# A change to a kernel

A Trainium2 kernel in raw Bass. Each change is traced through the code before it is run; then its result is given, and at the end why.

## The inputs

From the reference program:

~~~python
kernel_name = 'mk_seq_postln_d1_jaxref_r8_cc7ee3'
~~~

The reference program's inputs, by name, type and shape:

~~~text
L0_attn_x: float32 [4, 1024, 128]
L0_attn_Wq: float32 [128, 128]
L0_attn_bq: float32 [128]
L0_attn_Wk: float32 [128, 128]
L0_attn_bk: float32 [128]
L0_attn_Wv: float32 [128, 128]
L0_attn_bv: float32 [128]
L0_attn_Wo: float32 [128, 128]
L0_attn_bo: float32 [128]
L0_attn_phase_modulators: float32 [16, 16]
L0_attn_interference_weights: float32 [16]
L0_ffn_router_w: float32 [128, 9]
L0_ffn_router_b: float32 [9]
L0_ffn_w1: float32 [8, 128, 512]
L0_ffn_w2: float32 [8, 512, 128]
~~~

## The kernel

This version passes the check below. Parts that the changes do not touch are left out, as marked.

~~~python
from contextlib import ExitStack
import numpy as np
import concourse.bass as bass
from concourse import mybir
FP32 = mybir.dt.float32
I32 = mybir.dt.int32
ALU = mybir.AluOpType
ACT = mybir.ActivationFunctionType
AX = mybir.AxisListType
P = 128
B, S, E = 4, 1024, 128
H, D, W = 16, 8, 16
NE, F, NR = 8, 512, 9
KT = S // P
HALF = 512
NH = B * H
VC = 32
G = 4
QG = S // G
NCH = 2 * W
CK = KT // 2
SLOTS = 4
GT = 4
NG = B * S // (GT * P)
FC = F // P
SCALE = 1.0 / np.sqrt(D)
KERR = 2.7e-18 * 1000000.0
EPS = 1e-5
SAFE_SCORE = 9000.0
SAFE_PRODUCT = SAFE_SCORE / (SCALE * D)
MAGIC = 1.5 * 2.0 ** 23
TWO_PI = (6.28125, 0.0019352436065673828, 6.357301884918343e-08)
PI = 3.1415925
RSQRT_SEED = float(0x5F3759DF)
SP_FULLS, SP_FREES = KT + 2, KT + 1
def build(nc, x, wq, bq, wk, bk, wv, bv, wo, bo, pm, iw, rw, rb, w1, w2, out):
    qt_dram = nc.dram_tensor("qt_scratch", (B, P, S), FP32, kind="Internal").ap()
    kt_dram = nc.dram_tensor("kt_scratch", (B, P, S), FP32, kind="Internal").ap()
    v_dram = nc.dram_tensor("v_scratch", (B, P, KT, E), FP32, kind="Internal").ap()
    att_dram = nc.dram_tensor("att_scratch", (B * S // P, P, E), FP32, kind="Internal").ap()
    x_tiles = x.rearrange("b (t p) e -> (b t) p e", p=P)
    out_tiles = out.rearrange("b (t p) e -> (b t) p e", p=P)
    ctx = ExitStack()
    with ctx:
        def sb(name, shape, dt=FP32):
            return ctx.enter_context(nc.sbuf_tensor(name, shape, dt))
        def ps(name, shape):
            return ctx.enter_context(nc.psum_tensor(name, shape, FP32))
        def sem(name):
            return ctx.enter_context(nc.semaphore(name))
# ... lines 51 to 80 left out
        tr = ps("tr", [P, 2, HALF])
# ... lines 82 to 87 left out
        def apart(engine):
            engine.nop(nofuse=True)
        scale_step = sem("scale_step")
        sine_ready = sem("sine_ready")
        x_loaded = sem("x_loaded")
        xT_ready, xT_made = sem("xT_ready"), sem("xT_made")
        q_mm, k_mm, v_mm = sem("q_mm"), sem("k_mm"), sem("v_mm")
        q_made, k_made, v_made = sem("q_made"), sem("k_made"), sem("v_made")
        peak_made = sem("peak_made")
        qkv_stored = sem("qkv_stored")
        peak_rows, peak_step = sem("peak_rows"), sem("peak_step")
        xa = scores[:, 0, 0, :].rearrange("p (t e) -> p t e", e=E)
        xT = scores[:, 0, 1, :]
        CONST_DMAS = 12
        def sync_setup(sp):
            def everywhere(ap, n):
                return ap.rearrange("(o n) -> o n", o=1).to_broadcast([P, n])
            loads = [(wq_sb[:, :], wq), (wk_sb[:, :], wk), (wv_sb[:, :], wv), (wo_sb[:, :], wo),
                     (bq_sb[:, :], bq.rearrange("(p o) -> p o", o=1)),
                     (bk_sb[:, :], bk.rearrange("(p o) -> p o", o=1)),
                     (bv_sb[:, :], everywhere(bv, E)), (bo_sb[:, :], everywhere(bo, E)),
                     (rw_sb[:, :], rw), (rb_sb[:, :], everywhere(rb, NR)),
                     (pm_sb[:, :], everywhere(pm.rearrange("w h -> (w h)"), W * H)),
                     (wl_weight[:, :], everywhere(iw, W))]
            for dst, src in loads:
                sp.dma_start(dst, src).then_inc(consts_loaded, 16)
            with sp.Fori(0, B) as b:
                sp.wait_ge(xT_ready, b)
                sp.dma_start(xa, x_tiles[bass.ds(b * KT, KT)].rearrange("t p e -> p t e")).then_inc(x_loaded, 16)
                sp.wait_ge(q_made, b + 1)
                sp.dma_start(qt_dram[bass.ds(b, 1)].rearrange("o p s -> p (o s)"), qt[:, :]).then_inc(qkv_stored, 16)
                sp.wait_ge(k_made, b + 1)
                sp.dma_start(kt_dram[bass.ds(b, 1)].rearrange("o p s -> p (o s)"), kt_[:, :]).then_inc(qkv_stored, 16)
                sp.wait_ge(v_made, b + 1)
                sp.dma_start(v_dram[bass.ds(b, 1)].rearrange("o p t e -> p (o t) e"), vv[:, :, :]).then_inc(qkv_stored, 16)
        def pool_setup(pool):
            nc.gpsimd.memset(ident[:, :], 1.0)
            nc.gpsimd.memset(headmask[:, :], 1.0)
            for e in range(NR):
                nc.gpsimd.memset(rank[:, e:e + 1], float(NR - e))
            nc.gpsimd.memset(vh[:, :, :], 0.0).then_inc(mask_zeroed, 1)
            pool.wait_ge(mask_zeroed, 1)
            nc.gpsimd.memset(vh[:, :, D:D + 1], 1.0)
            nc.gpsimd.affine_select(out=ident[:, :], in_=ident[:, :], compare_op=ALU.is_equal, fill=0.0,
                                    base=0, pattern=[[-1, P]], channel_multiplier=1)
            nc.gpsimd.affine_select(out=headmask[:, :], in_=headmask[:, :], compare_op=ALU.is_ge, fill=0.0,
                                    base=0, pattern=[[-D, H]], channel_multiplier=1).then_inc(mask_zeroed, 1)
            pool.wait_ge(mask_zeroed, 2)
            nc.gpsimd.affine_select(out=headmask[:, :], in_=headmask[:, :], compare_op=ALU.is_ge, fill=0.0,
                                    base=D - 1, pattern=[[D, H]], channel_multiplier=-1).then_inc(consts_made, 1)
        def scalar_setup(act):
            act.wait_ge(scale_step, 5)
            nc.scalar.activation(trig[:, :], trig[:, :], ACT.Sin, scale=0.5).then_inc(sine_ready, 1)
            act.wait_ge(consts_loaded, 16 * CONST_DMAS)
            act.preload_act_table(ACT.Exp)
            with act.Fori(0, B) as b:
                act.wait_ge(q_mm, b + 1)
                act.wait_ge(qkv_stored, 48 * b)
                act.wait_ge(peak_made, b)
                nc.scalar.activation(qt[:, :], sc[:, 1, :], ACT.Identity, bias=bq_sb[:, 0:1]).then_inc(q_made, 1)
                act.wait_ge(k_mm, b + 1)
                nc.scalar.activation(kt_[:, :], sc[:, 0, :], ACT.Identity, bias=bk_sb[:, 0:1]).then_inc(k_made, 1)
        def tensor_setup(pe):
            pe.wait_ge(consts_made, 1)
            pe.wait_ge(consts_loaded, 16 * CONST_DMAS)
            with pe.Fori(0, B) as b:
                pe.wait_ge(x_loaded, 16 * (b + 1))
                pe.wait_ge(k_made, b)
                for t in range(KT):
                    last = nc.tensor.transpose(sc[:, 0, t * P:(t + 1) * P], xa[:, t, :], ident[:, :])
                last.then_inc(xT_ready, 1)
                pe.wait_ge(xT_made, b + 1)
                pe.wait_ge(q_made, b)
                for half in range(2):
                    cols = slice(half * HALF, (half + 1) * HALF)
                    last = nc.tensor.matmul(sc[:, 1, cols], wq_sb[:, :], xT[:, cols], start=True, stop=True)
                last.then_inc(q_mm, 1)
                for half in range(2):
                    cols = slice(half * HALF, (half + 1) * HALF)
                    last = nc.tensor.matmul(sc[:, 0, cols], wk_sb[:, :], xT[:, cols], start=True, stop=True)
                last.then_inc(k_mm, 1)
                pe.wait_ge(v_made, b)
                for t in range(KT):
                    last = nc.tensor.matmul(tr[:, t // 4, (t % 4) * P:(t % 4 + 1) * P], xT[:, t * P:(t + 1) * P],
                                            wv_sb[:, :], start=True, stop=True)
                last.then_inc(v_mm, 1)
            pe.wait_ge(peak_step, 1)
            for i in range(2):
                last = nc.tensor.matmul(pv[0:1, 0, i * P:(i + 1) * P], peak[:, i:i + 1], ident[:, :],
                                        start=True, stop=True)
            last.then_inc(peak_rows, 1)
        def vector_setup(dve):
# ... lines 180 to 191 left out
            nc.vector.tensor_tensor(pm_sb[:, :], trig[:, :], trig[:, :], ALU.mult).then_inc(scale_step, 1)
            dve.wait_ge(scale_step, 6)
            nc.vector.tensor_scalar(trig[:, :], pm_sb[:, :], -2.0, 1.0, ALU.mult, ALU.add).then_inc(scale_step, 1)
            dve.wait_ge(scale_step, 7)
            nc.vector.tensor_tensor(pm_sb[:, :], trig[:, :], trig[:, :], ALU.mult).then_inc(scale_step, 1)
            dve.wait_ge(scale_step, 8)
            nc.vector.tensor_scalar(scales[:, :], pm_sb[:, :], SCALE, None, ALU.mult).then_inc(scale_step, 1)
            with dve.Fori(0, B) as b:
                dve.wait_ge(xT_ready, b + 1)
                dve.wait_ge(v_mm, b)
                nc.vector.tensor_copy(xT, sc[:, 0, :]).then_inc(xT_made, 1)
                dve.wait_ge(v_mm, b + 1)
                dve.wait_ge(qkv_stored, 48 * b)
                nc.vector.tensor_tensor(vv[:, :, :], tr[:, :, :].rearrange("p a (t e) -> p (a t) e", e=E),
                                        bv_sb[:, :].rearrange("p (o e) -> p o e", o=1).to_broadcast([P, KT, E]),
                                        ALU.add).then_inc(v_made, 1)
                dve.wait_ge(q_made, b + 1)
                nc.vector.tensor_reduce(peak[:, bass.ds(b, 1)], qt[:, :], axis=AX.X, op=ALU.max,
                                        apply_absolute_value=True)
                dve.wait_ge(k_made, b + 1)
                nc.vector.tensor_reduce(peak[:, bass.ds(b + B, 1)], kt_[:, :], axis=AX.X, op=ALU.max,
                                        apply_absolute_value=True).then_inc(peak_made, 1)
            dve.wait_ge(peak_made, B)
            nc.vector.tensor_reduce(recip[:, 0, 0:2], peak[:, :].rearrange("p (i b) -> p i b", b=B), axis=AX.X, op=ALU.max).then_inc(peak_made, 1)
            dve.wait_ge(peak_made, B + 1)
            nc.vector.tensor_copy(peak[:, 0:2], recip[:, 0, 0:2]).then_inc(peak_step, 1)
            dve.wait_ge(peak_rows, 1)
            nc.vector.tensor_reduce(peak_row[:, :], pv[0:1, 0, 0:2 * P].rearrange("p (i q) -> p i q", q=P), axis=AX.X,
                                    op=ALU.max).then_inc(peak_step, 1)
            dve.wait_ge(peak_step, 2)
            nc.vector.tensor_tensor(product[:, :], peak_row[:, 0:1], peak_row[:, 1:2], ALU.mult).then_inc(peak_step, 1)
            dve.wait_ge(peak_step, 3)
            nc.vector.tensor_scalar(flag[:, :], product[:, :], SAFE_PRODUCT, None, ALU.is_lt).then_inc(flag_ready, 1)
        qk_loaded, v_loaded = sem("qk_loaded"), sem("v_loaded")
        att_made, att_stored = sem("att_made"), sem("att_stored")
        def load_qk(sp, b):
            sp.dma_start(qt[:, :], qt_dram[bass.ds(b, 1)].rearrange("o p s -> p (o s)")).then_inc(qk_loaded, 16)
            sp.dma_start(kt_[:, :], kt_dram[bass.ds(b, 1)].rearrange("o p s -> p (o s)")).then_inc(qk_loaded, 16)
        def load_v(sp, b):
            sp.dma_start(vv[:, :, :], v_dram[bass.ds(b, 1)].rearrange("o p t e -> p (o t) e")).then_inc(v_loaded, 16)
        def store_att(sp, b):
            for hb in range(2):
                dst = att_dram[bass.ds(b * KT, KT)].rearrange("(g two) p e -> two p g e", two=2)[hb]
                sp.dma_start(dst, att[:, hb * G:(hb + 1) * G, :]).then_inc(att_stored, 16)
        km_ready = sem("km_ready")
        sc_full = sem("sc_full")
        sc_free = sem("sc_free")
        colmax_ready = sem("colmax_ready")
        diff_ready = sem("diff_ready")
        probs_ready = sem("probs_ready")
        slot_free = sem("slot_free")
        vh_ready = sem("vh_ready")
        pv_read = sem("pv_read")
        tr_full, tr_read = sem("tr_full"), sem("tr_read")
        norm_step = sem("norm_step")
        def sync_main(sp):
            load_qk(sp, 0)
            load_v(sp, 0)
            with sp.Fori(1, B) as b:
                sp.wait_ge(sc_full, SP_FULLS * H * b)
                load_qk(sp, b)
                sp.wait_ge(vh_ready, H * b)
                load_v(sp, b)
                sp.wait_ge(att_made, H * b)
                store_att(sp, b - 1)
            sp.wait_ge(att_made, H * B)
            store_att(sp, B - 1)
        def pool_main(pool):
            pool.sem_inc(slot_free, SLOTS)
            with pool.Fori(0, NH) as n:
                pool.wait_ge(v_loaded, 16 * (n // H + 1))
                pool.wait_ge(slot_free, NCH * n + SLOTS)
                nc.gpsimd.tensor_copy(vh[:, :, 0:D], vv[:, :, bass.ds((n % H) * D, D)]).then_inc(vh_ready, 1)
        def scalar_main(act):
# ... lines 266 to 268 left out
            with act.Fori(0, NH) as n:
                with act.Fori(0, 4) as quad:
                    for i in range(8):
                        w, half = i // 2, i % 2
                        chunk = NCH * n + 8 * quad + i
                        if i < 2:
                            act.wait_ge(diff_ready, KT * n + CK * (half + 1))
                        if half == 0:
                            act.reg_load(scale, scale_bits[:, bass.ds((4 * quad + w) * H + n % H, 1)])
                        act.wait_ge(slot_free, chunk + 1)
                        apart(act)
                        nc.scalar.activation(ring[:, i % SLOTS, :],
                                             scores[:, bass.ds(n % 2, 1), half * CK:(half + 1) * CK, :].rearrange("p o k s -> p (o k s)"),
                                             ACT.Exp, scale=scale).then_inc(probs_ready, 1)
        def score_tile(pe, m, k, first=False):
            if k == 0:
# ... lines 285 to 287 left out
            elif k == 1:
                if not first:
                    pe.wait_ge(diff_ready, KT * m)
            else:
                pe.wait_ge(sc_free, SP_FREES * m + k - 1)
            for half in range(2):
# ... lines 294 to 296 left out
        def transpose_colmax(pe, m):
            pe.wait_ge(colmax_ready, m + 1)
            for t in range(KT):
                last = nc.tensor.transpose(sc[:, 0, t * P:(t + 1) * P], colmax[:, t * P:(t + 1) * P], ident[:, :])
            last.then_inc(sc_full, 1)
        def broadcast_rowmax(pe, m):
            pe.wait_ge(sc_free, SP_FREES * (m + 1))
            for t in range(KT):
                last = nc.tensor.matmul(sc[:, 1, t * P:(t + 1) * P], rowmax[:, t:t + 1].to_broadcast([P, P]),
                                        ident[:, :], start=True, stop=True)
            last.then_inc(sc_full, 1)
        def weigh_values(pe, n, w):
            bank, cols = (w // 2) % 2, slice((w % 2) * QG, (w % 2 + 1) * QG)
            if w == 0:
                pe.wait_ge(vh_ready, n + 1)
            for half in range(2):
                i = 2 * w + half
                pe.wait_ge(probs_ready, NCH * n + i + 1)
                for k in range(CK):
                    for g in range(G):
                        col = k * S + g * QG
                        last = nc.tensor.matmul(pv[g * VC:(g + 1) * VC, bank, cols], vh[:, half * CK + k, :],
                                                ring[:, i % SLOTS, col:col + QG],
                                                start=(half == 0 and k == 0), stop=(half == 1 and k == CK - 1))
                last.then_inc(slot_free, 1)
        def transpose_numer(pe, n, quad):
            pe.wait_ge(tr_read, 4 * n + quad)
            for pair in range(2):
                pe.wait_ge(pv_read, 8 * n + 2 * quad + pair + 1)
                for blk in range(4):
                    last = nc.tensor.transpose(tr[:, pair, blk * P:(blk + 1) * P],
                                               numer[:, pair, blk * P:(blk + 1) * P], ident[:, :])
            last.then_inc(tr_full, 1)
        def head_products(pe, n, nxt):
            for quad in range(4):
                if quad == 3 and nxt is not None:
                    transpose_colmax(pe, nxt)
                for wi in range(4):
                    if quad < 2 and nxt is not None:
                        score_tile(pe, nxt, 4 * quad + wi)
                    weigh_values(pe, n, 4 * quad + wi)
                    if quad == 3 and wi == 0 and nxt is not None:
                        broadcast_rowmax(pe, nxt)
                transpose_numer(pe, n, quad)
        def tensor_main(pe):
            pe.wait_ge(qk_loaded, 32)
# ... lines 343 to 349 left out
        def mask_keys(dve, m, first=False):
            if not first:
                dve.wait_ge(sc_full, SP_FULLS * m - 2)
            dve.wait_ge(qk_loaded, 32 * (m // H + 1) if not first else 32)
            nc.vector.tensor_scalar(km[:, :], kt_[:, :], headmask[:, bass.ds(m % H, 1)], None, ALU.mult).then_inc(km_ready, 1)
        def copy_scores(dve, m, k):
            dve.wait_ge(sc_full, SP_FULLS * m + k + 1)
            nc.vector.tensor_copy(scores[:, bass.ds(m % 2, 1), k, :].rearrange("p o s -> p (o s)"), sc[:, k % 2, :]).then_inc(sc_free, 1)
# ... lines 358 to 365 left out
        def row_max(dve, m):
            dve.wait_ge(sc_full, SP_FULLS * m + KT + 1)
            nc.vector.tensor_reduce(rowmax[:, :], sc[:, 0, :].rearrange("p (t k) -> p t k", k=P), axis=AX.X,
                                    op=ALU.max).then_inc(sc_free, 1)
        def subtract_max(dve, m, k):
            if k == 0:
                dve.wait_ge(sc_full, SP_FULLS * (m + 1))
            tile_ = scores[:, bass.ds(m % 2, 1), k, :].rearrange("p o s -> p (o s)")
            nc.vector.tensor_tensor(tile_, tile_, sc[:, 1, :], ALU.subtract).then_inc(diff_ready, 1)
        def copy_numer(dve, n, quad, pair):
            dve.wait_ge(slot_free, SLOTS + NCH * n + 8 * quad + 4 * (pair + 1))
            dve.wait_ge(tr_full, 4 * n + quad)
            nc.vector.tensor_copy(numer[:, pair, :], pv[:, pair, :]).then_inc(pv_read, 1)
        def normalise(dve, n, quad):
            dve.wait_ge(tr_full, 4 * n + quad + 1)
            blocks = tr[:, :, :].rearrange("p a (m c) -> p (a m) c", c=VC)
            nc.vector.reciprocal(recip[:, :, :].rearrange("p w t -> p (w t)"),
                                 blocks[:, :, D]).then_inc(norm_step, 1)
            dve.wait_ge(norm_step, 8 * n + 2 * quad + 1)
            nc.vector.tensor_tensor(coef[:, :, :], recip[:, :, :],
                                    wl_weight[:, 4 * quad:4 * quad + 4].rearrange("p (w o) -> p w o", o=1).to_broadcast([P, 4, 8]),
                                    ALU.mult).then_inc(norm_step, 1)
            dve.wait_ge(norm_step, 8 * n + 2 * quad + 2)
            nc.vector.tensor_tensor(parts[:, 4 * quad:4 * quad + 4, :, :].rearrange("p w t d -> p (w t) d"), blocks[:, :, 0:D],
                                    coef[:, :, :].rearrange("p w (t o) -> p (w t) o", o=1).to_broadcast([P, 32, D]),
                                    ALU.mult).then_inc(tr_read, 1)
        def sum_wavelengths(dve, n):
            dve.wait_ge(tr_read, 4 * (n + 1))
            dve.wait_ge(att_stored, 32 * (n // H))
            nc.vector.tensor_reduce(att[:, :, bass.ds((n % H) * D, D)], parts[:, :, :, :].rearrange("p w t d -> p t d w"),
                                    axis=AX.X, op=ALU.add).then_inc(att_made, 1)
        def vector_head(dve, n, nxt):
            if nxt is not None:
                mask_keys(dve, nxt)
                dve.wait_ge(probs_ready, NCH * n)
            for quad in range(4):
                for wi in range(4):
                    if nxt is not None:
                        if quad < 2:
                            copy_scores(dve, nxt, 4 * quad + wi)
                        elif quad == 2:
                            column_max(dve, nxt, wi)
                        elif wi == 0:
                            row_max(dve, nxt)
                        else:
                            for k in range(3 * (wi - 1), min(3 * wi, KT)):
                                subtract_max(dve, nxt, k)
                    if wi % 2 == 1:
                        copy_numer(dve, n, quad, wi // 2)
                normalise(dve, n, quad)
            sum_wavelengths(dve, n)
        def vector_main(dve):
# ... lines 418 to 427 left out
            vector_head(dve, NH - 1, None)
        gen_masked, gen_scores, gen_read = sem("gen_masked"), sem("gen_scores"), sem("gen_read")
        gen_step = sem("gen_step")
        gen_sine, gen_exp = sem("gen_sine"), sem("gen_exp")
        gen_angle, gen_shifted = sem("gen_angle"), sem("gen_shifted")
        gen_weighed = sem("gen_weighed")
        gen_tr, gen_tr_read, gen_pv = sem("gen_tr"), sem("gen_tr_read"), sem("gen_pv")
        g_raw, g_s, g_x, g_n, g_t, g_c = (scores[:, 0, i, :] for i in range(6))
        g_acc = scores[:, 0, 6, :]
        g_pT = scores[:, 0, 7, :]
        g_p = scores[:, 1, 0, :]
        g_max, g_neg, g_z, g_coef = (colmax[:, i:i + 1] for i in range(4))
        GEN_STEPS = 11
        def sync_general(sp):
            with sp.Fori(0, B) as b:
                sp.wait_ge(att_made, H * KT * b)
                load_qk(sp, b)
                load_v(sp, b)
                sp.wait_ge(att_made, H * KT * (b + 1))
                store_att(sp, b)
        def tensor_general(pe):
            with pe.Fori(0, NH) as n:
                with pe.Fori(0, KT) as t:
                    j = n * KT + t
                    pe.wait_ge(gen_masked, j + 1)
                    for half in range(2):
                        cols = slice(half * HALF, (half + 1) * HALF)
                        last = nc.tensor.matmul(sc[:, 0, cols], km[:, 0:P], kt_[:, cols], start=True, stop=True)
                    last.then_inc(gen_scores, 1)
                    pe.wait_ge(gen_weighed, 2 * W * (j + 1))
                    for k in range(KT):
                        last = nc.tensor.transpose(sc[:, 1, k * P:(k + 1) * P], g_acc[:, k * P:(k + 1) * P], ident[:, :])
                    last.then_inc(gen_tr, 1)
                    pe.wait_ge(gen_tr_read, j + 1)
                    for k in range(KT):
                        last = nc.tensor.matmul(pv[:, 0, 0:D], g_pT[:, k * P:(k + 1) * P],
                                                vv[:, k, bass.ds((n % H) * D, D)], start=(k == 0), stop=(k == KT - 1))
                    last.then_inc(gen_pv, 1)
# ... lines 466 to 470 left out
                    act.wait_ge(gen_shifted, j * W + w + 1)
                    nc.scalar.activation(g_p, g_t, ACT.Exp, bias=g_neg, accum_out=g_z).then_inc(gen_exp, 1)
        def vector_general(dve):
            with dve.Fori(0, NH) as n:
                with dve.Fori(0, KT) as t:
                    j = n * KT + t
                    dve.wait_ge(qk_loaded, 32 * (n // H + 1))
                    dve.wait_ge(v_loaded, 16 * (n // H + 1))
                    dve.wait_ge(gen_scores, j)
                    nc.vector.tensor_scalar(km[:, 0:P], qt[:, bass.ds(t * P, P)], headmask[:, bass.ds(n % H, 1)], None,
                                            ALU.mult).then_inc(gen_masked, 1)
                    dve.wait_ge(gen_scores, j + 1)
                    nc.vector.tensor_copy(g_raw, sc[:, 0, :])
                    dve.wait_ge(gen_tr, j)
                    nc.vector.memset(g_acc, 0.0).then_inc(gen_read, 1)
                    with dve.Fori(0, W) as w:
                        dve.wait_ge(gen_read, j + 1)
                        i = j * W + w
                        done = i * GEN_STEPS
                        nc.vector.tensor_scalar(g_s, g_raw, scales[:, bass.ds(w * H + n % H, 1)], None, ALU.mult).then_inc(gen_step, 1)
                        dve.wait_ge(gen_step, done + 1)
                        nc.vector.scalar_tensor_tensor(g_x, g_s, KERR, g_s, ALU.mult, ALU.mult).then_inc(gen_step, 1)
# ... lines 493 to 511 left out
                        dve.wait_ge(gen_exp, i + 1)
                        nc.vector.reciprocal(g_max, g_z).then_inc(gen_step, 1)
                        dve.wait_ge(gen_step, done + 11)
                        nc.vector.tensor_tensor(g_coef, g_max, wl_weight[:, bass.ds(w, 1)], ALU.mult).then_inc(gen_weighed, 1)
                        dve.wait_ge(gen_weighed, 2 * i + 1)
                        nc.vector.scalar_tensor_tensor(g_acc, g_p, g_coef, g_acc, ALU.mult, ALU.add).then_inc(gen_weighed, 1)
                        dve.wait_ge(gen_weighed, 2 * i + 2)
                        apart(dve)
                    dve.wait_ge(gen_tr, j + 1)
                    nc.vector.tensor_copy(g_pT, sc[:, 1, :]).then_inc(gen_tr_read, 1)
                    dve.wait_ge(gen_pv, j + 1)
                    dve.wait_ge(att_stored, 32 * (n // H))
                    nc.vector.tensor_copy(att[:, bass.ds((t % 2) * G + t // 2, 1), bass.ds((n % H) * D, D)].rearrange("p o d -> p (o d)"),
                                          pv[:, 0, 0:D]).then_inc(att_made, 1)
        weights = ring[:, :, :].rearrange("p s c -> p (s c)")
        w1_sb = weights[:, 0:NE * F].rearrange("p (e f) -> p e f", f=F)
        w2_sb = weights[:, NE * F:2 * NE * F].rearrange("p (e c d) -> p e c d", e=NE, d=E)
        pool_area = scores[:, :, :, :].rearrange("p a k s -> p (a k s)")
        def area(i, n=1):
            return pool_area[:, i * HALF:(i + n) * HALF]
        tiles = lambda a: a.rearrange("p (t e) -> p t e", e=E)
        xg, ag, aT, z, x1, x1T, z2, yo = (area(i) for i in range(8))
        hT = area(8, 2 * FC).rearrange("p (a c t) -> p a c t", a=2, t=HALF)
        stats = area(16)[:, 0:GT * 6].rearrange("p (t s) -> p t s", s=6)
        mv = area(17)[:, 0:GT * 2].rearrange("p (t s) -> p t s", s=2)
# ... lines 537 to 542 left out
        ff_attT, ff_attT_made = sem("ff_attT"), sem("ff_attT_made")
        ff_y, ff_x1, ff_x1T, ff_x1T_made = sem("ff_y"), sem("ff_x1"), sem("ff_x1T"), sem("ff_x1T_made")
        ff_logits, ff_logits_made, ff_exp = sem("ff_logits"), sem("ff_logits_made"), sem("ff_exp")
        ff_hidden, ff_gelu = sem("ff_hidden"), sem("ff_gelu")
        ff_expert, ff_added = sem("ff_expert"), sem("ff_added")
        ff_step = sem("ff_step")
        ff_out, ff_stored = sem("ff_out"), sem("ff_stored")
        def sync_ff(sp):
            sp.wait_ge(att_stored, 32 * B)
            sp.dma_start(w1_sb, w1.rearrange("e d f -> d e f")).then_inc(ff_weights, 16)
            sp.dma_start(w2_sb.rearrange("p e c d -> p (e c) d"), w2.rearrange("e (c p) d -> p (e c) d", p=P)).then_inc(ff_weights, 16)
            with sp.Fori(0, NG) as g:
                sp.wait_ge(ff_x1, g)
                sp.dma_start(tiles(xg), x_tiles[bass.ds(g * GT, GT)].rearrange("t p e -> p t e")).then_inc(ff_in, 16)
                sp.dma_start(tiles(ag), att_dram[bass.ds(g * GT, GT)].rearrange("t p e -> p t e")).then_inc(ff_in, 16)
                sp.wait_ge(ff_out, g + 1)
                sp.dma_start(out_tiles[bass.ds(g * GT, GT)].rearrange("t p e -> p t e"), tiles(yo)).then_inc(ff_stored, 16)
            sp.wait_ge(ff_stored, 16 * NG)
        def hidden(pe, g, e):
            for c in range(FC):
                i = e * FC + c
                if i < 4:
                    pe.wait_ge(ff_gelu, NE * FC * g)
                else:
                    pe.wait_ge(ff_gelu, NE * FC * g + i - 3)
                nc.tensor.matmul(sc[:, (i // 2) % 2, (i % 2) * HALF:(i % 2 + 1) * HALF], w1_sb[:, e, c * P:(c + 1) * P], x1T,
                                 start=True, stop=True).then_inc(ff_hidden, 1)
        def expert_out(pe, g, e):
            pe.wait_ge(ff_gelu, NE * FC * g + (e + 1) * FC)
            pe.wait_ge(ff_added, NE * g + e - 1 if e >= 1 else NE * g)
            for t in range(GT):
                for c in range(FC):
                    last = nc.tensor.matmul(tr[:, e % 2, t * P:(t + 1) * P], hT[:, e % 2, c, t * P:(t + 1) * P], w2_sb[:, e, c, :],
                                            start=(c == 0), stop=(c == FC - 1))
            last.then_inc(ff_expert, 1)
        def tensor_ff(pe):
            pe.wait_ge(ff_weights, 32)
            with pe.Fori(0, NG) as g:
                pe.wait_ge(ff_in, 32 * (g + 1))
                for t in range(GT):
                    last = nc.tensor.transpose(pv[:, 0, t * P:(t + 1) * P], tiles(ag)[:, t, :], ident[:, :])
                last.then_inc(ff_attT, 1)
                pe.wait_ge(ff_attT_made, g + 1)
                for t in range(GT):
                    last = nc.tensor.matmul(pv[:, 1, t * P:(t + 1) * P], aT[:, t * P:(t + 1) * P], wo_sb[:, :], start=True, stop=True)
                last.then_inc(ff_y, 1)
                pe.wait_ge(ff_x1, g + 1)
                for t in range(GT):
                    last = nc.tensor.transpose(pv[:, 0, t * P:(t + 1) * P], tiles(x1)[:, t, :], ident[:, :])
                last.then_inc(ff_x1T, 1)
                pe.wait_ge(ff_x1T_made, g + 1)
                for t in range(GT):
                    last = nc.tensor.matmul(pv[:, 1, t * NR:(t + 1) * NR], x1T[:, t * P:(t + 1) * P], rw_sb[:, :], start=True, stop=True)
                last.then_inc(ff_logits, 1)
                hidden(pe, g, 0)
                for e in range(NE):
                    if e + 1 < NE:
                        hidden(pe, g, e + 1)
                    expert_out(pe, g, e)
        def scalar_ff(act):
            with act.Fori(0, NG) as g:
                act.wait_ge(ff_logits_made, g + 1)
                nc.scalar.activation(ex, lg, ACT.Exp).then_inc(ff_exp, 1)
                for i in range(NE * FC):
                    act.wait_ge(ff_hidden, NE * FC * g + i + 1)
                    if i // FC >= 2 and i % FC == 0:
                        act.wait_ge(ff_expert, NE * g + i // FC - 1)
                    elif i % FC == 0:
                        act.wait_ge(ff_expert, NE * g)
                    nc.scalar.activation(hT[:, (i // FC) % 2, i % FC, :], sc[:, (i // 2) % 2, (i % 2) * HALF:(i % 2 + 1) * HALF],
                                         ACT.Gelu).then_inc(ff_gelu, 1)
        def vector_ff(dve):
            steps = [0]
            def body(g, total):
                def then(ins):
                    ins.then_inc(ff_step, 1)
                    steps[0] += 1
                    dve.wait_ge(ff_step, total * g + steps[0])
                def layer_norm(src, dst, signal):
                    for t in range(GT):
                        last = nc.vector.bn_stats(stats[:, t, :], tiles(src)[:, t, :])
                    then(last)
                    apart(dve)
                    for t in range(GT):
                        last = nc.vector.bn_aggr(mv[:, t, :], stats[:, t, :])
                    then(last)
                    then(nc.vector.tensor_scalar(var_, mv[:, :, 1], EPS, None, ALU.add))
                    then(nc.vector.tensor_scalar(y_.bitcast(I32), var_.bitcast(I32), -0.5, RSQRT_SEED, ALU.mult, ALU.add))
                    for _ in range(4):
                        then(nc.vector.tensor_tensor(t_, y_, y_, ALU.mult))
                        then(nc.vector.scalar_tensor_tensor(t_, t_, -0.5, var_, ALU.mult, ALU.mult))
                        then(nc.vector.scalar_tensor_tensor(y_, t_, 1.5, y_, ALU.add, ALU.mult))
                    for t in range(GT):
                        last = nc.vector.tensor_scalar(tiles(dst)[:, t, :], tiles(src)[:, t, :], mv[:, t, 0:1], y_[:, t:t + 1],
                                                       ALU.subtract, ALU.mult)
                    last.then_inc(signal, 1)
                def wide(a):
                    return a.rearrange("p (t o) -> p t o", o=1).to_broadcast([P, GT, NR])
                def pick(dst, src):
                    then(nc.vector.tensor_reduce(m4, src, axis=AX.X, op=ALU.max))
                    then(nc.vector.tensor_tensor(eq, src, wide(m4), ALU.is_equal))
                    then(nc.vector.tensor_tensor(eq, eq, rank[:, :].rearrange("p (o r) -> p o r", o=1).to_broadcast([P, GT, NR]), ALU.mult))
                    then(nc.vector.tensor_reduce(m4, eq, axis=AX.X, op=ALU.max))
                    then(nc.vector.tensor_tensor(dst, eq, wide(m4), ALU.is_equal))
# ... lines 647 to 651 left out
                then(nc.vector.tensor_tensor(z, z, pv[:, 1, :], ALU.add))
                layer_norm(z, x1, ff_x1)
                dve.wait_ge(ff_x1T, g + 1)
                nc.vector.tensor_copy(x1T, pv[:, 0, :]).then_inc(ff_x1T_made, 1)
# ... lines 656 to 666 left out
                pick(oh2, lg)
                then(nc.vector.tensor_tensor(oh, oh, oh2, ALU.add))
                then(nc.vector.tensor_tensor(gates, oh, pr, ALU.mult))
                for t in range(GT):
                    last = nc.vector.scalar_tensor_tensor(tiles(z2)[:, t, :], tiles(x1)[:, t, :], gates[:, t, NE:NE + 1],
                                                          tiles(x1)[:, t, :], ALU.mult, ALU.add)
                then(last)
                for e in range(NE):
                    dve.wait_ge(ff_expert, NE * g + e + 1)
                    if e:
                        dve.wait_ge(ff_added, NE * g + e)
                    for t in range(GT):
                        last = nc.vector.scalar_tensor_tensor(tiles(z2)[:, t, :], tr[:, e % 2, t * P:(t + 1) * P], gates[:, t, e:e + 1],
                                                              tiles(z2)[:, t, :], ALU.mult, ALU.add)
                    last.then_inc(ff_added, 1)
                dve.wait_ge(ff_added, NE * (g + 1))
                dve.wait_ge(ff_stored, 16 * g)
                layer_norm(z2, yo, ff_out)
                return steps[0]
            with dve.Fori(0, NG) as g:
                n = body(g, FF_STEPS)
                assert n == FF_STEPS, n
        FF_STEPS = 53
        @block.sync
        def _(sp):
            sync_setup(sp)
            sp.wait_ge(qkv_stored, 48 * B)
            sp.wait_ge(flag_ready, 1)
            safe = sp.value_load(flag[0:1, 0:1], min_val=0, max_val=1)
            with sp.If(safe == 1):
                sync_main(sp)
            with sp.Else():
                sync_general(sp)
            sync_ff(sp)
        @block.gpsimd
        def _(pool):
            pool_setup(pool)
            pool.wait_ge(flag_ready, 1)
            safe = pool.value_load(flag[0:1, 0:1], min_val=0, max_val=1)
            with pool.If(safe == 1):
                pool_main(pool)
            with pool.Else():
                pool.nop()
        @block.scalar
        def _(act):
            scalar_setup(act)
            act.wait_ge(flag_ready, 1)
            safe = act.value_load(flag[0:1, 0:1], min_val=0, max_val=1)
            with act.If(safe == 1):
                scalar_main(act)
            with act.Else():
                scalar_general(act)
            scalar_ff(act)
        @block.tensor
        def _(pe):
            tensor_setup(pe)
            pe.wait_ge(flag_ready, 1)
            safe = pe.value_load(flag[0:1, 0:1], min_val=0, max_val=1)
            with pe.If(safe == 1):
                tensor_main(pe)
            with pe.Else():
                tensor_general(pe)
            tensor_ff(pe)
        @block.vector
        def _(dve):
            vector_setup(dve)
            dve.wait_ge(flag_ready, 1)
            safe = dve.value_load(flag[0:1, 0:1], min_val=0, max_val=1)
            with dve.If(safe == 1):
                vector_main(dve)
            with dve.Else():
                vector_general(dve)
            vector_ff(dve)
_INS = ["L0_attn_x", "L0_attn_Wq", "L0_attn_bq", "L0_attn_Wk", "L0_attn_bk", "L0_attn_Wv", "L0_attn_bv",
        "L0_attn_Wo", "L0_attn_bo", "L0_attn_phase_modulators", "L0_attn_interference_weights",
        "L0_ffn_router_w", "L0_ffn_router_b", "L0_ffn_w1", "L0_ffn_w2"]
def kernel(**inputs):
# ... lines 744 to 747 left out
    for name in _INS:
        a = np.ascontiguousarray(inputs[name])
        arrays[f"in_{name}"] = a
        args.append(nc.dram_tensor(f"in_{name}", a.shape, mybir.dt.from_np(a.dtype), kind="ExternalInput").ap())
    args.append(nc.dram_tensor("out", (B, S, E), FP32, kind="ExternalOutput").ap())
# ... lines 753 to 756 left out
~~~

## The check

Each version is built for the chip and then run in the instruction-level simulator with its race detector on. The run must end, and the outputs must be finite and agree with the reference within bounds. A version can fail by a data race, a semaphore race, a deadlock, NaN or inf, wrong values, a read of memory that it has not written, or a refusal by the build. The simulator fills memory that was never written with NaN and refuses most reads of bytes that still belong to an earlier tile.

## Change 1, to the kernel above

~~~diff
--- before.py
+++ after.py
@@ -32,6 +32,7 @@
 TWO_PI = (6.28125, 0.0019352436065673828, 6.357301884918343e-08)
 PI = 3.1415925
 RSQRT_SEED = float(0x5F3759DF)
+START = 1
 SP_FULLS, SP_FREES = KT + 2, KT + 1
 def build(nc, x, wq, bq, wk, bk, wv, bv, wo, bo, pm, iw, rw, rb, w1, w2, out):
     qt_dram = nc.dram_tensor("qt_scratch", (B, P, S), FP32, kind="Internal").ap()
@@ -112,15 +113,19 @@
             for dst, src in loads:
                 sp.dma_start(dst, src).then_inc(consts_loaded, 16)
             with sp.Fori(0, B) as b:
-                sp.wait_ge(xT_ready, b)
+                sp.wait_ge(xT_ready, b + START)
                 sp.dma_start(xa, x_tiles[bass.ds(b * KT, KT)].rearrange("t p e -> p t e")).then_inc(x_loaded, 16)
-                sp.wait_ge(q_made, b + 1)
+                sp.wait_ge(q_made, b + 1 + START)
                 sp.dma_start(qt_dram[bass.ds(b, 1)].rearrange("o p s -> p (o s)"), qt[:, :]).then_inc(qkv_stored, 16)
-                sp.wait_ge(k_made, b + 1)
+                sp.wait_ge(k_made, b + 1 + START)
                 sp.dma_start(kt_dram[bass.ds(b, 1)].rearrange("o p s -> p (o s)"), kt_[:, :]).then_inc(qkv_stored, 16)
-                sp.wait_ge(v_made, b + 1)
+                sp.wait_ge(v_made, b + 1 + START)
                 sp.dma_start(v_dram[bass.ds(b, 1)].rearrange("o p t e -> p (o t) e"), vv[:, :, :]).then_inc(qkv_stored, 16)
         def pool_setup(pool):
+            for started in (xT_ready, q_made, k_made, v_mm, v_made, peak_made, qkv_stored, probs_ready, tr_full,
+                            tr_read, att_made, att_stored, gen_scores, gen_tr, ff_x1, ff_gelu, ff_expert,
+                            ff_added, ff_stored):
+                pool.sem_inc(started, START)
             nc.gpsimd.memset(ident[:, :], 1.0)
             nc.gpsimd.memset(headmask[:, :], 1.0)
             for e in range(NR):
@@ -142,8 +147,8 @@
             act.preload_act_table(ACT.Exp)
             with act.Fori(0, B) as b:
                 act.wait_ge(q_mm, b + 1)
-                act.wait_ge(qkv_stored, 48 * b)
-                act.wait_ge(peak_made, b)
+                act.wait_ge(qkv_stored, 48 * b + START)
+                act.wait_ge(peak_made, b + START)
                 nc.scalar.activation(qt[:, :], sc[:, 1, :], ACT.Identity, bias=bq_sb[:, 0:1]).then_inc(q_made, 1)
                 act.wait_ge(k_mm, b + 1)
                 nc.scalar.activation(kt_[:, :], sc[:, 0, :], ACT.Identity, bias=bk_sb[:, 0:1]).then_inc(k_made, 1)
@@ -152,12 +157,12 @@
             pe.wait_ge(consts_loaded, 16 * CONST_DMAS)
             with pe.Fori(0, B) as b:
                 pe.wait_ge(x_loaded, 16 * (b + 1))
-                pe.wait_ge(k_made, b)
+                pe.wait_ge(k_made, b + START)
                 for t in range(KT):
                     last = nc.tensor.transpose(sc[:, 0, t * P:(t + 1) * P], xa[:, t, :], ident[:, :])
                 last.then_inc(xT_ready, 1)
                 pe.wait_ge(xT_made, b + 1)
-                pe.wait_ge(q_made, b)
+                pe.wait_ge(q_made, b + START)
                 for half in range(2):
                     cols = slice(half * HALF, (half + 1) * HALF)
                     last = nc.tensor.matmul(sc[:, 1, cols], wq_sb[:, :], xT[:, cols], start=True, stop=True)
@@ -166,7 +171,7 @@
                     cols = slice(half * HALF, (half + 1) * HALF)
                     last = nc.tensor.matmul(sc[:, 0, cols], wk_sb[:, :], xT[:, cols], start=True, stop=True)
                 last.then_inc(k_mm, 1)
-                pe.wait_ge(v_made, b)
+                pe.wait_ge(v_made, b + START)
                 for t in range(KT):
                     last = nc.tensor.matmul(tr[:, t // 4, (t % 4) * P:(t % 4 + 1) * P], xT[:, t * P:(t + 1) * P],
                                             wv_sb[:, :], start=True, stop=True)
@@ -197,23 +202,23 @@
             dve.wait_ge(scale_step, 8)
             nc.vector.tensor_scalar(scales[:, :], pm_sb[:, :], SCALE, None, ALU.mult).then_inc(scale_step, 1)
             with dve.Fori(0, B) as b:
-                dve.wait_ge(xT_ready, b + 1)
-                dve.wait_ge(v_mm, b)
+                dve.wait_ge(xT_ready, b + 1 + START)
+                dve.wait_ge(v_mm, b + START)
                 nc.vector.tensor_copy(xT, sc[:, 0, :]).then_inc(xT_made, 1)
-                dve.wait_ge(v_mm, b + 1)
-                dve.wait_ge(qkv_stored, 48 * b)
+                dve.wait_ge(v_mm, b + 1 + START)
+                dve.wait_ge(qkv_stored, 48 * b + START)
                 nc.vector.tensor_tensor(vv[:, :, :], tr[:, :, :].rearrange("p a (t e) -> p (a t) e", e=E),
                                         bv_sb[:, :].rearrange("p (o e) -> p o e", o=1).to_broadcast([P, KT, E]),
                                         ALU.add).then_inc(v_made, 1)
-                dve.wait_ge(q_made, b + 1)
+                dve.wait_ge(q_made, b + 1 + START)
                 nc.vector.tensor_reduce(peak[:, bass.ds(b, 1)], qt[:, :], axis=AX.X, op=ALU.max,
                                         apply_absolute_value=True)
-                dve.wait_ge(k_made, b + 1)
+                dve.wait_ge(k_made, b + 1 + START)
                 nc.vector.tensor_reduce(peak[:, bass.ds(b + B, 1)], kt_[:, :], axis=AX.X, op=ALU.max,
                                         apply_absolute_value=True).then_inc(peak_made, 1)
-            dve.wait_ge(peak_made, B)
+            dve.wait_ge(peak_made, B + START)
             nc.vector.tensor_reduce(recip[:, 0, 0:2], peak[:, :].rearrange("p (i b) -> p i b", b=B), axis=AX.X, op=ALU.max).then_inc(peak_made, 1)
-            dve.wait_ge(peak_made, B + 1)
+            dve.wait_ge(peak_made, B + 1 + START)
             nc.vector.tensor_copy(peak[:, 0:2], recip[:, 0, 0:2]).then_inc(peak_step, 1)
             dve.wait_ge(peak_rows, 1)
             nc.vector.tensor_reduce(peak_row[:, :], pv[0:1, 0, 0:2 * P].rearrange("p (i q) -> p i q", q=P), axis=AX.X,
@@ -252,9 +257,9 @@
                 load_qk(sp, b)
                 sp.wait_ge(vh_ready, H * b)
                 load_v(sp, b)
-                sp.wait_ge(att_made, H * b)
+                sp.wait_ge(att_made, H * b + START)
                 store_att(sp, b - 1)
-            sp.wait_ge(att_made, H * B)
+            sp.wait_ge(att_made, H * B + START)
             store_att(sp, B - 1)
         def pool_main(pool):
             pool.sem_inc(slot_free, SLOTS)
@@ -311,7 +316,7 @@
                 pe.wait_ge(vh_ready, n + 1)
             for half in range(2):
                 i = 2 * w + half
-                pe.wait_ge(probs_ready, NCH * n + i + 1)
+                pe.wait_ge(probs_ready, NCH * n + i + 1 + START)
                 for k in range(CK):
                     for g in range(G):
                         col = k * S + g * QG
@@ -320,7 +325,7 @@
                                                 start=(half == 0 and k == 0), stop=(half == 1 and k == CK - 1))
                 last.then_inc(slot_free, 1)
         def transpose_numer(pe, n, quad):
-            pe.wait_ge(tr_read, 4 * n + quad)
+            pe.wait_ge(tr_read, 4 * n + quad + START)
             for pair in range(2):
                 pe.wait_ge(pv_read, 8 * n + 2 * quad + pair + 1)
                 for blk in range(4):
@@ -374,10 +379,10 @@
             nc.vector.tensor_tensor(tile_, tile_, sc[:, 1, :], ALU.subtract).then_inc(diff_ready, 1)
         def copy_numer(dve, n, quad, pair):
             dve.wait_ge(slot_free, SLOTS + NCH * n + 8 * quad + 4 * (pair + 1))
-            dve.wait_ge(tr_full, 4 * n + quad)
+            dve.wait_ge(tr_full, 4 * n + quad + START)
             nc.vector.tensor_copy(numer[:, pair, :], pv[:, pair, :]).then_inc(pv_read, 1)
         def normalise(dve, n, quad):
-            dve.wait_ge(tr_full, 4 * n + quad + 1)
+            dve.wait_ge(tr_full, 4 * n + quad + 1 + START)
             blocks = tr[:, :, :].rearrange("p a (m c) -> p (a m) c", c=VC)
             nc.vector.reciprocal(recip[:, :, :].rearrange("p w t -> p (w t)"),
                                  blocks[:, :, D]).then_inc(norm_step, 1)
@@ -390,14 +395,14 @@
                                     coef[:, :, :].rearrange("p w (t o) -> p (w t) o", o=1).to_broadcast([P, 32, D]),
                                     ALU.mult).then_inc(tr_read, 1)
         def sum_wavelengths(dve, n):
-            dve.wait_ge(tr_read, 4 * (n + 1))
-            dve.wait_ge(att_stored, 32 * (n // H))
+            dve.wait_ge(tr_read, 4 * (n + 1) + START)
+            dve.wait_ge(att_stored, 32 * (n // H) + START)
             nc.vector.tensor_reduce(att[:, :, bass.ds((n % H) * D, D)], parts[:, :, :, :].rearrange("p w t d -> p t d w"),
                                     axis=AX.X, op=ALU.add).then_inc(att_made, 1)
         def vector_head(dve, n, nxt):
             if nxt is not None:
                 mask_keys(dve, nxt)
-                dve.wait_ge(probs_ready, NCH * n)
+                dve.wait_ge(probs_ready, NCH * n + START)
             for quad in range(4):
                 for wi in range(4):
                     if nxt is not None:
@@ -440,10 +445,10 @@
         GEN_STEPS = 11
         def sync_general(sp):
             with sp.Fori(0, B) as b:
-                sp.wait_ge(att_made, H * KT * b)
+                sp.wait_ge(att_made, H * KT * b + START)
                 load_qk(sp, b)
                 load_v(sp, b)
-                sp.wait_ge(att_made, H * KT * (b + 1))
+                sp.wait_ge(att_made, H * KT * (b + 1) + START)
                 store_att(sp, b)
         def tensor_general(pe):
             with pe.Fori(0, NH) as n:
@@ -476,12 +481,12 @@
                     j = n * KT + t
                     dve.wait_ge(qk_loaded, 32 * (n // H + 1))
                     dve.wait_ge(v_loaded, 16 * (n // H + 1))
-                    dve.wait_ge(gen_scores, j)
+                    dve.wait_ge(gen_scores, j + START)
                     nc.vector.tensor_scalar(km[:, 0:P], qt[:, bass.ds(t * P, P)], headmask[:, bass.ds(n % H, 1)], None,
                                             ALU.mult).then_inc(gen_masked, 1)
-                    dve.wait_ge(gen_scores, j + 1)
+                    dve.wait_ge(gen_scores, j + 1 + START)
                     nc.vector.tensor_copy(g_raw, sc[:, 0, :])
-                    dve.wait_ge(gen_tr, j)
+                    dve.wait_ge(gen_tr, j + START)
                     nc.vector.memset(g_acc, 0.0).then_inc(gen_read, 1)
                     with dve.Fori(0, W) as w:
                         dve.wait_ge(gen_read, j + 1)
@@ -517,10 +522,10 @@
                         nc.vector.scalar_tensor_tensor(g_acc, g_p, g_coef, g_acc, ALU.mult, ALU.add).then_inc(gen_weighed, 1)
                         dve.wait_ge(gen_weighed, 2 * i + 2)
                         apart(dve)
-                    dve.wait_ge(gen_tr, j + 1)
+                    dve.wait_ge(gen_tr, j + 1 + START)
                     nc.vector.tensor_copy(g_pT, sc[:, 1, :]).then_inc(gen_tr_read, 1)
                     dve.wait_ge(gen_pv, j + 1)
-                    dve.wait_ge(att_stored, 32 * (n // H))
+                    dve.wait_ge(att_stored, 32 * (n // H) + START)
                     nc.vector.tensor_copy(att[:, bass.ds((t % 2) * G + t // 2, 1), bass.ds((n % H) * D, D)].rearrange("p o d -> p (o d)"),
                                           pv[:, 0, 0:D]).then_inc(att_made, 1)
         weights = ring[:, :, :].rearrange("p s c -> p (s c)")
@@ -548,28 +553,28 @@
         ff_step = sem("ff_step")
         ff_out, ff_stored = sem("ff_out"), sem("ff_stored")
         def sync_ff(sp):
-            sp.wait_ge(att_stored, 32 * B)
+            sp.wait_ge(att_stored, 32 * B + START)
             sp.dma_start(w1_sb, w1.rearrange("e d f -> d e f")).then_inc(ff_weights, 16)
             sp.dma_start(w2_sb.rearrange("p e c d -> p (e c) d"), w2.rearrange("e (c p) d -> p (e c) d", p=P)).then_inc(ff_weights, 16)
             with sp.Fori(0, NG) as g:
-                sp.wait_ge(ff_x1, g)
+                sp.wait_ge(ff_x1, g + START)
                 sp.dma_start(tiles(xg), x_tiles[bass.ds(g * GT, GT)].rearrange("t p e -> p t e")).then_inc(ff_in, 16)
                 sp.dma_start(tiles(ag), att_dram[bass.ds(g * GT, GT)].rearrange("t p e -> p t e")).then_inc(ff_in, 16)
                 sp.wait_ge(ff_out, g + 1)
                 sp.dma_start(out_tiles[bass.ds(g * GT, GT)].rearrange("t p e -> p t e"), tiles(yo)).then_inc(ff_stored, 16)
-            sp.wait_ge(ff_stored, 16 * NG)
+            sp.wait_ge(ff_stored, 16 * NG + START)
         def hidden(pe, g, e):
             for c in range(FC):
                 i = e * FC + c
                 if i < 4:
-                    pe.wait_ge(ff_gelu, NE * FC * g)
+                    pe.wait_ge(ff_gelu, NE * FC * g + START)
                 else:
-                    pe.wait_ge(ff_gelu, NE * FC * g + i - 3)
+                    pe.wait_ge(ff_gelu, NE * FC * g + i - 3 + START)
                 nc.tensor.matmul(sc[:, (i // 2) % 2, (i % 2) * HALF:(i % 2 + 1) * HALF], w1_sb[:, e, c * P:(c + 1) * P], x1T,
                                  start=True, stop=True).then_inc(ff_hidden, 1)
         def expert_out(pe, g, e):
-            pe.wait_ge(ff_gelu, NE * FC * g + (e + 1) * FC)
-            pe.wait_ge(ff_added, NE * g + e - 1 if e >= 1 else NE * g)
+            pe.wait_ge(ff_gelu, NE * FC * g + (e + 1) * FC + START)
+            pe.wait_ge(ff_added, NE * g + e - 1 if e >= 1 else NE * g + START)
             for t in range(GT):
                 for c in range(FC):
                     last = nc.tensor.matmul(tr[:, e % 2, t * P:(t + 1) * P], hT[:, e % 2, c, t * P:(t + 1) * P], w2_sb[:, e, c, :],
@@ -586,7 +591,7 @@
                 for t in range(GT):
                     last = nc.tensor.matmul(pv[:, 1, t * P:(t + 1) * P], aT[:, t * P:(t + 1) * P], wo_sb[:, :], start=True, stop=True)
                 last.then_inc(ff_y, 1)
-                pe.wait_ge(ff_x1, g + 1)
+                pe.wait_ge(ff_x1, g + 1 + START)
                 for t in range(GT):
                     last = nc.tensor.transpose(pv[:, 0, t * P:(t + 1) * P], tiles(x1)[:, t, :], ident[:, :])
                 last.then_inc(ff_x1T, 1)
@@ -606,9 +611,9 @@
                 for i in range(NE * FC):
                     act.wait_ge(ff_hidden, NE * FC * g + i + 1)
                     if i // FC >= 2 and i % FC == 0:
-                        act.wait_ge(ff_expert, NE * g + i // FC - 1)
+                        act.wait_ge(ff_expert, NE * g + i // FC - 1 + START)
                     elif i % FC == 0:
-                        act.wait_ge(ff_expert, NE * g)
+                        act.wait_ge(ff_expert, NE * g + START)
                     nc.scalar.activation(hT[:, (i // FC) % 2, i % FC, :], sc[:, (i // 2) % 2, (i % 2) * HALF:(i % 2 + 1) * HALF],
                                          ACT.Gelu).then_inc(ff_gelu, 1)
         def vector_ff(dve):
@@ -672,15 +677,15 @@
                                                           tiles(x1)[:, t, :], ALU.mult, ALU.add)
                 then(last)
                 for e in range(NE):
-                    dve.wait_ge(ff_expert, NE * g + e + 1)
+                    dve.wait_ge(ff_expert, NE * g + e + 1 + START)
                     if e:
-                        dve.wait_ge(ff_added, NE * g + e)
+                        dve.wait_ge(ff_added, NE * g + e + START)
                     for t in range(GT):
                         last = nc.vector.scalar_tensor_tensor(tiles(z2)[:, t, :], tr[:, e % 2, t * P:(t + 1) * P], gates[:, t, e:e + 1],
                                                               tiles(z2)[:, t, :], ALU.mult, ALU.add)
                     last.then_inc(ff_added, 1)
-                dve.wait_ge(ff_added, NE * (g + 1))
-                dve.wait_ge(ff_stored, 16 * g)
+                dve.wait_ge(ff_added, NE * (g + 1) + START)
+                dve.wait_ge(ff_stored, 16 * g + START)
                 layer_norm(z2, yo, ff_out)
                 return steps[0]
             with dve.Fori(0, NG) as g:
@@ -690,7 +695,7 @@
         @block.sync
         def _(sp):
             sync_setup(sp)
-            sp.wait_ge(qkv_stored, 48 * B)
+            sp.wait_ge(qkv_stored, 48 * B + START)
             sp.wait_ge(flag_ready, 1)
             safe = sp.value_load(flag[0:1, 0:1], min_val=0, max_val=1)
             with sp.If(safe == 1):
~~~

### Trace

1. The diff, in order.
- `START = 1`, a new constant.
- `sync_setup`: four SP waits gain START (`xT_ready`, `q_made`, `k_made`, `v_made`).
- `pool_setup`: a new loop raises 19 semaphores by 1, ahead of the memsets.
- `scalar_setup`, `tensor_setup`, `vector_setup`: waits on `qkv_stored`, `peak_made`, `k_made`, `q_made`, `v_made`, `xT_ready`, `v_mm` gain START.
- `sync_main`, `weigh_values`, `transpose_numer`, `copy_numer`, `normalise`, `sum_wavelengths`, `vector_head`: waits on `att_made`, `probs_ready`, `tr_read`, `tr_full`, `att_stored` gain START.
- `sync_general`, `vector_general`: `att_made`, `gen_scores`, `gen_tr`, `att_stored`.
- `sync_ff`, `hidden`, `expert_out`, `tensor_ff`, `scalar_ff`, `body`: `att_stored`, `ff_x1`, `ff_stored`, `ff_gelu`, `ff_added`, `ff_expert`.
- `block.sync`: `qkv_stored` before the flag. No buffer, bank or shape changes.

2. Start of setup: can the first waits be met? SP needs `xT_ready >= 1` at b=0. Pool raises it with no wait in front. PE then needs `x_loaded >= 16` and `k_made >= 1`, and Pool gives the latter. PE's transposes bring `xT_ready` to 2, and DVE waits for b+1+START = 2. At b=3 SP waits for 4, which the start plus three batches give, and DVE waits for 5, the fourth. No cycle appears.

3. Can a wait on one of these be met by a real increment instead of Pool's, leaving a semaphore race? `xT_ready`: PE's first increment needs `x_loaded`, which needs SP past the wait Pool met. `q_made`: ACT raises it after `qkv_stored >= 1` and `peak_made >= 1`; those come after `q_made` and `k_made` in Pool's tuple. `v_mm`: PE raises it after `v_made >= 1`, later in the tuple. `v_made`: DVE raises it only after `v_mm >= 2`. `peak_made`: DVE first waits for `q_made >= 2`, behind ACT's own wait on `peak_made`. Each Pool increment precedes the first real one.

4. The later semaphores: `probs_ready`, `tr_full`, `ff_added` and the rest? All 19 increments stand before the `affine_select` that signals `consts_made`. PE waits for `consts_made` before anything, and `flag_ready` descends from PE through `peak_rows`. All later users wait for `flag_ready`, so the starting value is fixed for them.

5. The DMA semaphores. `qkv_stored` is now 1 + 48b before batch b; ACT waits for 48b + 1, exactly all three stores of every earlier batch. After four batches SP waits for 193 = 1 + 192. `att_stored` ends at 1 + 128, and `sync_ff` waits for 129. `ff_stored` ends at 1 + 64, waited as 65. The Trainium skill's DMA page says a DMA semaphore must be 0 at first DMA use and waited for in multiples of 16. These three break that advice; whether the build enforces it is not stated. It remains a smaller risk.

6. Attention, safe branch. For n=0, w=0, half=0 PE waits for `probs_ready >= 2`: start plus the first exponential. Last: 32·63 + 31 + 2 = 2049, equal to 1 + 64·32. `transpose_numer` at n=0, quad=0 needs `tr_read >= 1`, met by the start; quad=1 needs 2, after one `normalise`. `normalise` at quad 0 needs `tr_full >= 2`, one real signal. `sum_wavelengths` at n=0 needs `tr_read >= 5`, four real ones. `att_made` for the last store needs 65 = 1 + 64. These match. `slot_free`, `vh_ready`, `sc_full` and `sc_free` take no start and no changed wait. The omitted lines of `score_tile`, `tensor_main`, `column_max`, `vector_main` and `scalar_main` are not judged.

7. General branch. DVE at j=0 needs `gen_scores >= 1`, the start, then 2, the first matmuls. `gen_tr` goes 1 then 2 likewise. `att_made` per batch is 128(b+1)+1. Counts agree on the printed lines; the omitted part of `scalar_general` is not judged.

8. Feed-forward, `ff_gelu`. For i<4 the wait is 32g + 1. For i=4 it is 32g + 2, one gelu done, freeing `sc[:, 0, 0:HALF]`, which i=4 rewrites. `expert_out` e=0 needs 32g + 5, four gelus. `ff_x1`: SP at g=0 waits for 1, PE for 2. These are sound.

9. `ff_expert`. ACT at i=8 waits for 8g + 2 - 1 + 1 = 8g + 2: expert 0's matmuls done, so `hT[:, 0]` is free. DVE for expert e waits for 8g + e + 2. Correct.

10. `ff_added` in `expert_out`: `pe.wait_ge(ff_added, NE * g + e - 1 if e >= 1 else NE * g + START)`. How does it parse? The conditional binds weaker than `+`, so START belongs only to the else arm. At g=0: e=0 waits for 1, e=1 for 0, e=2 for 1, e=3 for 2, e=7 for 6. The real counter is 1 + additions completed. So e=2 is let through with zero additions, and e=3 with one.

11. Does that leave a buffer open? e=2 writes `tr[:, 0, ...]`, the bank that DVE reads for expert 0 in `scalar_tensor_tensor(... tr[:, e % 2, ...] ...)`. Only after those reads does `ff_added` reach 2. Before the change, the wait for 1 meant exactly that addition. For e=1 at g >= 1, bank 1's last reader is the previous group's expert 7, covered by the e=0 wait of 8g + 1.

12. Does another wait carry the order? Between e=0 and e=2, PE waits in `hidden` and `expert_out` on `ff_gelu`. ACT's gelus depend on `ff_hidden` (PE), and at i=8 on `ff_expert` (PE). Neither includes a DVE read of `tr`. The earlier edge through `ff_logits_made` to ACT's `ex` precedes the expert additions. DVE's own `ff_expert >= 2` orders PE's e=0 write before the read, not the read before PE's e=2 write. Nothing closes it.

13. How near is the overlap? DVE runs the chained steps of `pick` and the gates before its first expert addition, while PE needs only gelus. PE may overwrite bank 0 before expert 0 is read, or write during the read. The Trainium skill's PSUM page says a TensorE write and a VectorE read of one bank and quadrant at once raise a collision. From e=2 to e=7 in each group the same hole recurs.

14. Forecast. The unordered pair, PE's e=2 matmuls into `tr` bank 0 against DVE's expert-0 reads, exists on every schedule and should be reported as a data race; wrong sums would be its consequence. The DMA start value ranks below, as possible only. No deadlock follows, since the short waits ask for less.

Verdict before the run: it fails with a data race (chance of passing: 4 in 100).

### Result

The version failed with a data race.

~~~text
PsumBankConflict: PSUM bank conflict (core 0): PE WRITE(tr) and the earlier DVE READ(tr) both use PSUM bank 2, partitions 0-31, and nothing orders them: the earlier instruction is DVE instruction #2840 and engine PE is only synchronized with DVE instructions through #2816.
Prior Instruction I-3314 : DVE TensorScalarPtr out=[dt.float32@scores_set+3456:[[16384, 128], [1, 128]]] in=[dt.float32@tr_set+384:[[1024, 128], [1, 128]], dt.float32@scores_set+9491:[[16384, 128], [1, 1]], dt.float32@scores_set+3456:[[16384, 128], [1, 128]]] op0=AluOpType.mult reverse0=False op1=AluOpType.add reverse1=False apply_transpose=False is_tensor_scalar_addr=False is_scalar_tensor_tensor=True is_tensor_tensor_scan=False negate_second_output=False  update:S[ff_added]++1
Current Instruction I-2323 :  PE Matmult wait:S[ff_added]>=R[PE_tmp_2252] out=[dt.float32@tr_set:[[1024, 128], [1, 128]]] in=[dt.float32@ring_set+5120:[[16384, 128], [1, 128]], dt.float32@scores_set+4096:[[16384, 128], [1, 128]]] start_tensor_calc=True stop_tensor_calc=False tile_size=(128, 128) tile_position=(0, 0) 
~~~

## Trying a fix

Steps 10 to 12 found it. Matmult I-2323 is e=2: `ring_set+5120` is 4096 + 2·512, its output `tr` bank 0. I-3314, at `tr_set+384`, is expert 0's read for t=3. Its `ff_added` increment goes uncounted, because START sits only in the else arm.

~~~diff
--- before.py
+++ after.py
@@ -575,5 +575,5 @@
         def expert_out(pe, g, e):
             pe.wait_ge(ff_gelu, NE * FC * g + (e + 1) * FC + START)
-            pe.wait_ge(ff_added, NE * g + e - 1 if e >= 1 else NE * g + START)
+            pe.wait_ge(ff_added, (NE * g + e - 1 if e >= 1 else NE * g) + START)
             for t in range(GT):
                 for c in range(FC):
~~~

With START on both arms, e=2 waits for 8g + 2, so expert 0's addition is counted; e=7 waits for 8g + 7, six additions. No cycle arises: DVE's addition for expert e-2 needs only PE's earlier `ff_expert`. No other printed wait has this slip. The remaining risk is `ff_stored`, waited as 16g + 1 and finally 65, and left-out lines; both look smaller than the cured fault. Chance of passing: 93 in 100.

The patched version passed the check.

The run confirms that START on both arms of the `ff_added` wait orders expert 0's read before e=2's writes; nothing was run on a chip. The patch cures the race and adds no order that the original kernel lacked. The forecast's "finally 65" is false: NG is 8, so the last `ff_stored` wait is 129. "needs only PE's earlier `ff_expert`" is too narrow: from expert 1 on, DVE also waits on `ff_added`.

## Why change 1 failed

The deciding rule is operator precedence, in the code's Python: `+` binds tighter than the conditional. Before the change both arms counted from zero, so e=2's wait for 8g + 1 included expert 0's addition. On a chip, harm: sums can be overwritten unread, and the Trainium skill's PSUM page says a TensorE write and a VectorE read on one bank and quadrant at once raise `PSUM_COLLISION`.

The trace in hindsight. Step 10 decided it by parsing the conditional; steps 11 and 12 showed that nothing else orders the read, and the run reported the pair that step 14 forecast.

Step 5 is false: "`ff_stored` ends at 1 + 64, waited as 65". NG = 4096 / 512 = 8, so it ends at 1 + 16·8 = 129, waited as 129; the counts still agree.

Step 5's other doubt, DMA semaphores that do not start at 0, also stands in the patched version. Build and simulator accept it there; the chip side is not run. Steps 6 and 7 left unprinted bodies unjudged.

To carry over. When a semaphore is given a starting value and its waits are shifted by that constant, parse each wait that holds a conditional expression and evaluate both arms, since, without parentheses around the conditional, a `+ START` at the end joins only the else arm.
